# A change to a kernel

A Trainium2 kernel in raw Bass. Each change is traced through the code before it is run; then its result is given, and at the end why.

## The inputs

From the reference program:

~~~python
kernel_name = 'mk_gnn_preln_d2_gnn_r16_56b960'
~~~

The reference program's inputs, by name, type and shape:

~~~text
x: float32 [6250, 256]
src: int32 [100000]
dst: int32 [100000]
edge_weight1: float32 [100000, 1]
node_vec1: float32 [6250, 1]
L0_gnn_Wq: float32 [256, 256]
L0_gnn_bq: float32 [256]
L0_gnn_Wk: float32 [256, 256]
L0_gnn_bk: float32 [256]
L0_gnn_Wv: float32 [256, 256]
L0_gnn_bv: float32 [256]
L1_gnn_att_w1: float32 [513, 256]
L1_gnn_att_b1: float32 [256]
L1_gnn_att_w2: float32 [256, 1]
L1_gnn_att_b2: float32 [1]
L1_gnn_mlp_w1: float32 [256, 256]
L1_gnn_mlp_b1: float32 [256]
L1_gnn_mlp_w2: float32 [256, 256]
L1_gnn_mlp_b2: float32 [256]
~~~

## The kernel

This version passes the check below. Parts that the changes do not touch are left out, as marked.

~~~python
import itertools
import math
from contextlib import ExitStack
import concourse.bass as bass
from concourse import mybir
F32 = mybir.dt.float32
BF16 = mybir.dt.bfloat16
I32 = mybir.dt.int32
I16 = mybir.dt.int16
ALU = mybir.AluOpType
ACT = mybir.ActivationFunctionType
AX = mybir.AxisListType
# ... lines 13 to 19 left out
NB = -(-NODES // ROWS)
# ... lines 21 to 41 left out
    def wait(self, back=0):
# ... lines 43 to 45 left out
class Stage(ExitStack):
# ... lines 47 to 53 left out
    def gather_sem(self, m, name):
        return m.ctx.enter_context(self.nc.semaphore(f"{self.tag}_{name}"))
# ... lines 56 to 96 left out
RT = -(-ET // P)
FULL = ET // P
WORD = 13
TOP = 1 << 17
LOW, HIGH = 7, 17
LEVELS = range(LOW + 1, HIGH + 1)
WIDE = 1 << (HIGH - LOW)
N_SUB = LOW * (LOW + 1) // 2 + sum(level for level in LEVELS)
PART = (1 << 16) // ROWS
assert all((n + 1) * PART >> 16 == n // ROWS for n in range(NP_))
assert NP_ <= 1 << WORD and ET <= WIDE and RT == SCOL and RT * P <= WIDE
def turn_sign(level, t):
    b, last = t >> (level - LOW), (ET - 1) >> (level - LOW)
    return 1.0 if b % 2 == 1 or b == last else -1.0
def fill_signs(nc, m, pool, put):
# ... lines 112 to 117 left out
    for level in LEVELS:
        row, size = m.sign[:, level - LOW - 1, :], 1 << (level - LOW)
        want = [turn_sign(level - 1, t) * turn_sign(level, t) for t in range(ET)]
# ... lines 121 to 127 left out
        for _, run in itertools.groupby(enumerate(odd), lambda it: (it[1] - it[0], want[it[1]])):
# ... lines 129 to 138 left out
assert ROUNDS * RB == NB
class Products:
    HALF = RB // 2
    STATS = ((0, 4), (4, 8), (8, 12), (12, 16), (16, 20), (20, 20), (20, 23), (23, 26), (26, 28), (28, 30))
    UNITS = 7
    def __init__(self, nc, m, ctx):
# ... lines 145 to 147 left out
        self.nc, self.m, self.done, self.unit_at = nc, m, 0, 0
        slots, at = m.first_slots, [m.sign_words]
# ... lines 150 to 155 left out
        self.eps, m.odd, m.lane_i = take(1), take(1), take(1).bitcast(I32)
        assert at[0] <= FIRST_SLOT
        at[0] = FIRST_SLOT
        self.rows = take(2 * self.HALF * 2 * DIM).rearrange("p (n b d) -> p n b d", n=2, b=self.HALF)
# ... lines 160 to 162 left out
        assert at[0] <= slots.shape[1]
# ... lines 164 to 180 left out
        for rows in STRIPES:
# ... lines 182 to 190 left out
        for rows in STRIPES:
            sp.dma_start(to[rows], self.rows[rows, h % 2]).then_inc(self.rows_out[h % 2], 16)
    def sync_vectors(self, sp):
        m = self.m
        for n, b in enumerate((m.in_bq, m.in_bv, m.in_bk)):
            sp.dma_start(self.vec[32 * n:32 * n + 32, :], b.rearrange("(p c) -> p c", c=8)).then_inc(self.vec_in, 16)
    def sync_weights(self, sp):
        m = self.m
        for n, w in enumerate((m.in_wq, m.in_wv, m.in_wk)):
# ... lines 200 to 208 left out
        V, parts = self.nc.vector, self.parts
# ... lines 210 to 227 left out
        V = self.nc.vector
# ... lines 229 to 246 left out
    def tensor(self, pe, count):
        for n in range(self.done, self.done + count):
            if n == 0:
                pe.wait_ge(self.w_in, 48)
                pe.wait_ge(self.bias_in, 16)
                self.turn(pe, 0)
                self.turn(pe, 1)
            pe.wait_ge(self.evac, n + 1)
            if n:
                pe.wait_ge(self.qv_out, n)
            self.product(self.pj[:, 0, 0:DIM], n, 0)
            self.product(self.pj[:, 0, DIM:2 * DIM], n, 1).then_inc(self.qv, 1)
            if n:
                pe.wait_ge(self.k_out, n)
            self.product(self.pj[:, 1, 0:DIM], n, 2).then_inc(self.k, 1)
            if n + 2 < NB:
                self.turn(pe, n + 2)
        self.done += count
        assert self.done <= NB
    def stats(self, act, g, first, last):
        A, stat = self.nc.scalar, self.stat
        for s in range(first, last):
# ... lines 269 to 279 left out
            elif kind == 1:
# ... lines 281 to 291 left out
                if b == 0:
                    act.wait_ge(self.norm_in, g + 1)
                A.activation(row, row, ACT.Relu, scale=stat(g, 4)[:, b:b + 1], bias=stat(g, 5)[:, b:b + 1]).then_inc(self.normed, 1)
    def evacuate(self, act, n):
        act.wait_ge(self.turned, n + 1)
        if n >= 4:
            act.wait_ge(self.k, n - 3)
        self.nc.scalar.copy(self.hT[:, n % 4].rearrange("p c n -> p (c n)"), self.pt[:, n % 2, 0:2 * P]).then_inc(self.evac, 1)
    def scalar_first(self, act):
        self.stats(act, 0, 0, 3 * RB)
        self.evacuate(act, 0)
    def scalar(self, act, count):
        A = self.nc.scalar
        for u in range(self.unit_at, self.unit_at + count):
            n, part = divmod(u, self.UNITS)
            if part == 0:
                if n + 1 < NB:
                    self.evacuate(act, n + 1)
            elif part <= 4:
                g, j = n // RB + 1, n % RB
                first, last = self.STATS[j]
                if g < ROUNDS and first + part - 1 < last:
                    self.stats(act, g, first + part - 1, first + part)
            elif part == 5:
                h, b = divmod(n, self.HALF)
                act.wait_ge(self.qv, n + 1)
                if b == 0 and h >= 2:
                    act.wait_ge(self.rows_out[h % 2], 32 * (h // 2))
                A.copy(self.rows[:, h % 2, b, :], self.pj[:, 0, :]).then_inc(self.qv_out, 1)
            else:
                act.wait_ge(self.k, n + 1)
                A.copy(self.m.keys[:, n * AW:n * AW + DIM], self.pj[:, 1, 0:DIM]).then_inc(self.k_out, 1)
        self.unit_at += count
        assert self.unit_at <= NB * self.UNITS
class Order:
    def __init__(self, nc, m, ctx, tag, key_in, other_in, weighed, e):
        sb = lambda n, s, d: ctx.enter_context(nc.sbuf_tensor(f"{tag}_{n}", s, d))
        sem = lambda n: ctx.sem(f"{tag}_{n}")
        self.key_in, self.other_in, self.weighed, self.e = key_in, other_in, weighed, e
        self.W = 2 if weighed else 1
        SC = steps_cols(SPAN)
        if weighed:
            self.blkT, self.offT = m.late_blk[0:SC, :], m.late_off[0:SC, :]
        else:
            self.blkT, self.offT = sb("blkT", [SC, P], F32), sb("offT", [SC, P], I16)
        self.blk_i, self.tile_i = sb("blk_i", [P, RT], I32), sb("tile_i", [P, SC], I32)
        tail = m.low_tail.shape[1]
        self.stp = sb("stp", [P, 6, RT], F32) if weighed else m.low_tail[:, tail - 6 * RT:tail].rearrange("p (n j) -> p n j", j=RT)
        (self.zeroed, self.loaded, self.dv, self.k_ready, self.k_turned, self.listed, self.stored, self.ready, self.summed, self.cut,
         self.turned, self.spread_out, self.placed) = (sem(n) for n in (
             "zeroed", "loaded", "dve", "k_ready", "k_turned", "listed", "stored", "ready", "summed", "cut", "turned", "spread_out",
             "placed"))
        self.got_in = ctx.gather_sem(m, f"{tag}_got_in")
        if weighed:
            self.lines_out, self.lk_out = m.late_lines, m.late_near
            self.near_no = m.late_no
            self.wv, self.w_copied, self.w_moved, self.w_turned = (sem(n) for n in ("dve_w", "w_copied", "w_moved", "w_turned"))
        else:
# ... lines 350 to 359 stand in the diff
        sb = lambda n, s, d: ctx.enter_context(nc.sbuf_tensor(f"sort_{n}", s, d))
        pb = lambda n, s: ctx.enter_context(nc.psum_tensor(f"sort_{n}", s, F32))
        sem = ctx.sem
        guest = Products(nc, m, ctx)
        D = Order(nc, m, ctx, "by_dst", m.in_dst, m.in_src, False, by_dst)
        S = Order(nc, m, ctx, "by_src", m.in_src, m.in_dst, True, by_src)
        SC, N = steps_cols(SPAN), steps_cols(SPAN) * P * SPAN * P
        row_i = sb("row_i", [P, 2, RT, P], I32)
        kr = [sb(f"kr{n}", [P, RT * P], F32) for n in range(2)]
        kc = [sb(f"kc{n}", [P, WIDE], F32) for n in range(2)]
        wr = [sb(f"wr{n}", [P, RT * P], F32) for n in range(2)]
        wc = [sb(f"wc{n}", [P, WIDE], F32) for n in range(2)]
        mask = sb("mask", [P, 2, WIDE // 2], I32)
        lane_i = m.lane_i
        junk = m.low_tail[:, 3 * DIM // 2:3 * DIM // 2 + ET // SPAN]
        assert 3 * DIM // 2 + ET // SPAN + 6 * RT <= m.low_tail.shape[1]
        got_all = m.late_got
        part_i = sb("part_i", [P, 2, SC, SPAN, P], I32)
        spread = part_i.rearrange("p n j i e -> p (n j i e)")[:, 0:RT * P].bitcast(F32).rearrange("p (j e) -> p j e", e=P)
        part = sb("part", [P, 2, SC, SPAN, P], F32)
        scol_dst = sb("scol", [P, SC * P * SPAN * 2], I32)
        scol_src = guest.x.rearrange("p n b d -> p (n b d)")[:, 0:SC * P * SPAN * 3].bitcast(I32)
# ... lines 382 to 388 stand in the diff
        rows = lambda ap: ap.rearrange("p (j e) -> p j e", e=P)
        flat = lambda t: t.rearrange("p b n -> p (b n)")
        got_of = lambda o: got_all[:, 0:SC * SPAN * o.W * P].rearrange("p (j i w e) -> p j i w e", j=SC, i=SPAN, w=o.W)
        scol_of = lambda o: (scol_src if o is S else scol_dst).rearrange("p (x n) -> p x n", n=1 + o.W)
        with nc.Block() as block:
            @block.sync
            def _(sp):
                def load(o):
                    sp.wait_ge(o.zeroed, 1)
                    for n, src in enumerate((o.key_in, o.other_in)):
                        sp.dma_start(row_i[:, n, 0:FULL, :], src[0:FULL * P, :].rearrange("(j t) e -> t j e", t=P)).then_inc(o.loaded, 16)
                        sp.dma_start(row_i[0:ET - FULL * P, n, FULL, :], src[FULL * P:ET, :]).then_inc(o.loaded, 16)
                def load_weights():
                    sp.wait_ge(w_zeroed, 1)
                    sp.dma_start(rows(wr[0][:, :])[:, 0:FULL, :], m.in_w[0:FULL * P, :].rearrange("(j t) e -> t j e", t=P)).then_inc(S.loaded, 16)
# ... lines 404 to 410 stand in the diff
                def store_offsets(o):
                    sp.wait_ge(o.ready, 3)
                    sp.dma_start(o.e.off.rearrange("o (j s) -> (o j) s", s=P), o.offT[:, :]).then_inc(o.lines_out, 16)
                    sp.dma_start(o.e.blk[0:1, 1:].rearrange("o (j s) -> (o j) s", s=P), o.blkT[:, :]).then_inc(o.lines_out, 16)
                    sp.dma_start(o.e.blk[0:1, 0:1], m.minus[0:1, 0:1]).then_inc(o.lines_out, 16)
                def store_cols(o):
                    sp.wait_ge(o.spread_out, SPAN * (1 + o.W))
                    sp.dma_start(o.e.cols, scol_of(o)).then_inc(o.lines_out, 16)
                load(D)
                guest.sync_vectors(sp)
                guest.load(sp, 0)
                guest.sync_weights(sp)
                guest.load(sp, 1)
                load_weights()
                load(S)
                guest.store(sp, 0)
                guest.load(sp, 2)
                guest.store(sp, 1)
                guest.store(sp, 2)
                store_sorted(D)
                store_offsets(D)
                guest.load(sp, 3)
                sp.wait_ge(D.cut, 1)
                sp.dma_start(D.e.marks[0:1, P:P + N].rearrange("o (j s x) -> s (o j) x", s=P, x=SPAN * P),
                             part[:, 0].rearrange("s j i e -> s j (i e)")).then_inc(D.lk_out, 16)
                sp.dma_start(D.e.marks[0:1, P - 1:P], m.minus[0:1, 0:1]).then_inc(D.lk_out, 16)
                sp.dma_start(D.e.marks[0:1, P + N:P + N + 1], m.minus[0:1, 0:1]).then_inc(D.lk_out, 16)
                sp.wait_ge(D.lk_out, 48)
                for n, first in enumerate((P - 1, P + SPAN * P)):
                    ends = D.e.marks[0:1, first:first + N].rearrange("o (j s x) -> s (o j) x", s=P, x=SPAN * P)
                    sp.dma_start(D.edge[:, n, :], ends[:, :, 0], allow_slow_non_contiguous=True).then_inc(D.edge_in, 16)
                store_cols(D)
                sp.wait_ge(D.penned, 1)
                sp.dma_start(D.e.pens.rearrange("(j s i) n -> s j (i n)", s=P, i=SPAN), D.pens.rearrange("s j i n -> s j (i n)")).then_inc(D.lines_out, 16)
                guest.store(sp, 3)
                guest.store(sp, 4)
                guest.load(sp, 4)
                for h in range(5, NB // guest.HALF - 1):
                    guest.store(sp, h)
                store_sorted(S)
                guest.store(sp, NB // guest.HALF - 1)
                sp.wait_ge(D.lines_out, 16 * 5)
                for h in range(PRE_GROUPS):
                    sp.dma_start(m.at_col[:, h, :, :], D.e.cols[:, h * G:(h + 1) * G, :]).then_inc(m.at_col_in[h], 16)
                store_offsets(S)
                sp.wait_ge(S.cut, 1)
                sp.dma_start(S.e.lk.rearrange("o (j s x) -> s (o j) x", s=P, x=SPAN * P),
                             S.near_no.rearrange("s j i e -> s j (i e)")).then_inc(S.lk_out, 16)
                for j in range(SC):
                    sp.dma_start(S.e.w[0:1, j * SPAN * P * P:(j + 1) * SPAN * P * P].rearrange("o (s i n) -> s (o i) n", i=SPAN, n=P),
                                 got_of(S)[:, j, :, 1, :].bitcast(F32)).then_inc(S.lines_out, 16)
                store_cols(S)
            @block.vector
            def _(dve):
                V = nc.vector
                ln_of = {D: Links(dve, D.dv), S: Links(dve, S.dv)}
                lw = Links(dve, S.wv)
                sm_of = {o: Small(dve, V, ln) for o, ln in ln_of.items()}
                V.memset(row_i[:, :, FULL, :], 0).then_inc(D.zeroed, 1)
                V.memset(wr[0][:, FULL * P:RT * P], 0.0).then_inc(w_zeroed, 1)
                for t in kc:
                    ln_of[D].mark(V.memset(t[:, ET:WIDE], BIG))
# ... lines 473 to 482 left out
                def pack(o):
                    ln = ln_of[o]
                    dve.wait_ge(o.loaded, 32 * (1 + o.W))
                    ln.mark(V.tensor_scalar(row_i[:, 0], row_i[:, 0], float(TOP), None, ALU.add))
                    ln.wait()
                    ln.mark(V.tensor_single_scalar(row_i[:, 0], row_i[:, 0], WORD, ALU.logical_shift_left))
# ... lines 489 to 491 left out
                    ln.mark(V.tensor_scalar(rows(kr[0][:, :]), row_i[:, 0].bitcast(F32), m.odd[:, 0:1], None, ALU.mult))
                def network(o, between):
                    ln, at = ln_of[o], [0]
                    def exchange(k, w, lo, hi, pairs, halves=None):
# ... lines 496 to 498 left out
                        if o.weighed:
# ... lines 500 to 503 left out
                        if o.weighed:
                            ln.wait(2)
                            dve.wait_ge(o.w_copied, at[0])
                            if halves:
                                both = swap.unsqueeze(2).to_broadcast([P, pairs[0], 2, pairs[1]])
                                V.copy_predicated(halves(w[b]), both, halves(w[a])[:, :, ::-1, :]).then_inc(S.wv, 2)
                                lw.n += 2
                            else:
                                lw.mark(V.copy_predicated(lo(w[b]), swap, hi(w[a])))
                                lw.mark(V.copy_predicated(hi(w[b]), swap, lo(w[a])))
                        between(at[0])
                    def in_halves(t, end):
                        a, b = at[0] % 2, (at[0] + 1) % 2
                        at[0] += 1
                        ln.wait()
                        done = []
                        for u, v in HALVES:
                            pair = lambda n: t[n][:, u * P:min(v * P, end)].rearrange("p (b s) -> p b s", s=2)
                            ln.mark(V.tensor_tensor(pair(b)[:, :, 0:1], pair(a)[:, :, 0:1], pair(a)[:, :, 1:2], ALU.min))
                            ln.mark(V.tensor_tensor(pair(b)[:, :, 1:2], pair(a)[:, :, 0:1], pair(a)[:, :, 1:2], ALU.max))
                            done.append(ln.n)
                        halves_done.append(done)
                        between(at[0])
                    def in_rows(size, mirrored):
                        half = size // 2
                        view = lambda t: t[:, :].rearrange("p (b s) -> p b s", s=size)
                        hi = lambda t: view(t)[:, :, half:size][:, :, ::-1] if mirrored else view(t)[:, :, half:size]
                        halves = None if mirrored else lambda t: t[:, :].rearrange("p (b v s) -> p b v s", v=2, s=half)
                        exchange(kr, wr, lambda t: view(t)[:, :, 0:half], hi, (RT * P // size, half), halves)
                    def in_cols(d):
                        blocks = -(-ET // (2 * d))
                        view = lambda t: t[:, 0:blocks * 2 * d].rearrange("p (b s) -> p b s", s=2 * d)
                        halves = lambda t: t[:, 0:blocks * 2 * d].rearrange("p (b v s) -> p b v s", v=2, s=d)
                        exchange(kc, wc, lambda t: view(t)[:, :, 0:d], lambda t: view(t)[:, :, d:2 * d], (blocks, d), halves)
                    for level in range(1, LOW + 1):
                        in_rows(1 << level, True)
                        for q in range(level - 1, 0, -1):
                            in_rows(1 << q, False)
                    turn = 0
                    dve.wait_ge(signed, 1)
                    if not o.weighed:
                        halves_done.append([ln.n, ln.n])
                    for level in LEVELS:
                        b = at[0] % 2
                        if o.weighed:
                            ln.wait()
                            dve.sem_inc(o.k_ready, 1)
                        for half, (u, v) in enumerate(HALVES):
                            dve.wait_ge(o.k_turned, 2 * turn + half + 1)
                            n = min(v * P, ET) - u * P
                            ln.mark(V.tensor_tensor(kc[b][:, u * P:u * P + n], pk[:, half, 0:n], m.sign[:, level - LOW - 1, u * P:u * P + n], ALU.mult))
                        turn += 1
                        for q in range(level - LOW - 1, 0, -1):
                            in_cols(1 << q)
                        if o.weighed:
                            in_cols(1)
                            ln.wait()
                            dve.sem_inc(o.k_ready, 1)
                        else:
                            in_halves(kc, ET)
                        b = at[0] % 2
                        for half, (u, v) in enumerate(HALVES):
# ... lines 566 to 578 stand in the diff
                    dve.sem_inc(o.listed, 1)
                def finish(o, step):
                    ln, sm, stp, blk_i = ln_of[o], sm_of[o], o.stp, o.blk_i
# ... lines 582 to 588 stand in the diff
                        sm.do(V.scalar_tensor_tensor(stp[:, 5, :], blk_i[:, :], 0.0, stp[:, 4, :], ALU.add, ALU.add))
                        sm.tt(spread[:, :, :], m.ident[:, :].unsqueeze(1).to_broadcast([P, RT, P]), bcast(stp[:, 5, :], P), ALU.mult)
                        dve.sem_inc(o.ready, 1)
                    elif step == 1:
                        dve.wait_ge(o.summed, 1)
                        firsts = flat(ps)[:, SPAN:ET:SPAN]
                        for j in range(SC):
                            ln.mark(V.tensor_scalar(junk[:, 1:ET // SPAN], firsts, m.step_no[:, j:j + 1], 0.0, ALU.is_le, ALU.add,
                                                    accum_out=tile[:, j:j + 1]))
                            ln.wait()
                        sm.do(V.tensor_copy(o.tile_i[:, :], tile))
                        dve.sem_inc(o.ready, 1)
                        sm.tt(block, m.step_no[:, 0:SC], tile, ALU.subtract)
                        sm.ts(lift, block, float(ROWS), float(TOP), ALU.mult, ALU.add)
                        sm.ts(off, block, float(NB - 1), float(o.e.stride), ALU.min, ALU.mult)
                        dve.sem_inc(o.placed, 1)
                    elif step == 2:
                        dve.wait_ge(o.summed, 2)
                        ln.mark(V.tensor_copy(o.offT[:, :], ps[0:SC, 0, 0:P]))
                        ln.mark(V.tensor_copy(o.blkT[:, :], ps[0:SC, 0, P:2 * P]))
                        ln.wait()
                        dve.sem_inc(o.ready, 1)
                    elif step == 3:
                        dve.wait_ge(o.got_in, 16 * SC)
                        if o is S:
                            dve.wait_ge(D.lk_out, 48)
                        ln.mark(V.tensor_single_scalar(part_i[:, 0], got[:, :, :, 0, :], WORD, ALU.logical_shift_right))
                        ln.mark(V.tensor_single_scalar(part_i[:, 1], got[:, :, :, 0, :], (1 << WORD) - 1, ALU.bitwise_and))
                        ln.wait(1)
                        lift_all = bcast(lift, SPAN * P)
                        join = lambda t: t.rearrange("s j i e -> s j (i e)")
                        ln.mark(V.tensor_tensor(join(part[:, 0]), join(part_i[:, 0]), lift_all, ALU.subtract))
                        ln.wait(1)
                        ln.mark(V.tensor_copy(part[:, 1], part_i[:, 1]))
                        if o.weighed:
                            ln.wait(1)
                            ln.mark(V.tensor_copy(o.near_no[:, :, :, :], part[:, 0]))
                        ln.wait()
                        dve.sem_inc(o.cut, 1)
                    elif step == 4:
                        if o is S:
                            dve.wait_ge(D.lines_out, 16 * 5)
                        cols_of = lambda n: scol[:, :, n].rearrange("e (x i) -> e x i", i=SPAN)
                        for i in range(SPAN):
                            dve.wait_ge(o.turned, i + 1)
                            V.tensor_copy(cols_of(1)[:, :, i].bitcast(F32), place(pk, SPAN, i, SC)).then_inc(o.spread_out, 1)
                        for i in range(SPAN):
                            dve.wait_ge(o.turned, SPAN + i + 1)
                            V.tensor_copy(cols_of(0)[:, :, i], place(ps, SPAN, i, SC)).then_inc(o.spread_out, 1)
                        if o.weighed:
                            for i in range(SPAN):
                                dve.wait_ge(o.turned, 2 * SPAN + i + 1)
                                V.tensor_copy(cols_of(2)[:, :, i].bitcast(F32), place(guest.pj, SPAN, i, SC)).then_inc(o.spread_out, 1)
                        else:
                            dve.wait_ge(o.spread_out, 2 * SPAN)
                    else:
                        dve.wait_ge(o.edge_in, 32)
                        lk, last, pens = part[:, 0], P - 1, o.pens
# ... lines 647 to 649 left out
                        ln.mark(V.tensor_tensor(pens[:, :, 0, 0], lk[:, :, 0, 0], prev, NE))
                        ln.mark(V.tensor_tensor(pens[:, :, 1, 0], lk[:, :, 1, 0], lk[:, :, 0, last], NE))
                        ln.mark(V.tensor_tensor(pens[:, :, 0, P], lk[:, :, 1, 0], lk[:, :, 0, last], NE))
                        ln.mark(V.tensor_tensor(pens[:, :, 1, P], lk[:, :, 1, last], after, NE))
                        ln.mark(V.tensor_tensor(pens[:, :, 0, P + 1], lk[:, :, 0, last], prev, NE))
                        ln.mark(V.tensor_tensor(pens[:, :, 1, P + 1], lk[:, :, 1, last], lk[:, :, 0, last], NE))
                        ln.mark(V.tensor_tensor(pens[:, :, 0, P + 2], lk[:, :, 0, 0], lk[:, :, 1, 0], NE))
                        ln.mark(V.tensor_tensor(pens[:, :, 1, P + 2], lk[:, :, 1, 0], after, NE))
                        ln.mark(V.tensor_copy(pens[:, :, :, P + 3], lk[:, :, :, 0]))
                        ln.wait()
                        sm.ts(pens[:, :, :, 0:P + 3], pens[:, :, :, 0:P + 3], -BIG, None, ALU.mult)
                        dve.sem_inc(o.penned, 1)
                def between_dst(s):
                    if s == 3:
                        guest.split_bias(dve)
                    if s == FIRST - LOW:
                        guest.vector(dve, 0)
                    if s == sub_of(11, LOW - 2):
                        guest.vector(dve, 1)
                    if s == sub_of(16, LOW // 2):
                        guest.vector(dve, 2)
                def between_src(s):
                    if s in FINISH_AT:
                        finish(D, FINISH_AT[s])
                    if s == sub_of(8, 1):
                        guest.vector(dve, 3)
                    if s == sub_of(13, 1 - (13 - LOW)):
                        guest.vector(dve, 4)
                pack(D)
                ln_of[D].wait()
                V.memset(row_i[:, :, FULL, :], 0).then_inc(S.zeroed, 1)
                network(D, between_dst)
                finish(D, 0)
                pack(S)
                dve.wait_ge(D.stored, 32)
                network(S, between_src)
                for step in range(5):
                    finish(S, step)
            @block.tensor
            def _(pe):
                T = nc.tensor
                def turn(o, n):
                    to_cols = n % 2 == 0
                    done = FIRST + sum(level - LOW for level in LEVELS[0:(n + 1) // 2]) + LOW * (n // 2)
                    a = done % 2
                    if o.weighed:
                        pe.wait_ge(o.k_ready, n + 1)
                    for half, (u, v) in enumerate(HALVES):
                        if not o.weighed:
                            pe.wait_ge(o.dv, halves_done[n][half])
                        for j in range(u, v):
                            last = T.transpose(pk[:, half, (j - u) * P:(j - u + 1) * P], (kr if to_cols else kc)[a][:, j * P:(j + 1) * P], m.ident[:, :])
                        last.then_inc(o.k_turned, 1)
                    if o.weighed:
                        pe.wait_ge(o.wv, 2 * done)
                        for half, (u, v) in enumerate(HALVES):
                            for j in range(u, v):
                                last = T.transpose(pw[:, half, (j - u) * P:(j - u + 1) * P], (wr if to_cols else wc)[a][:, j * P:(j + 1) * P], m.ident[:, :])
# ... lines 708 to 713 stand in the diff
                def offsets(o):
                    pe.wait_ge(o.placed, 1)
                    T.transpose(ps[0:SC, 0, 0:P], o.stp[:, 3, 0:SC], m.ident[:, :])
                    T.transpose(ps[0:SC, 0, P:2 * P], o.stp[:, 1, 0:SC], m.ident[:, :]).then_inc(o.summed, 1)
                def turn_parts(o, to, rows_of):
                    for i in range(SPAN):
                        spot = place(to, SPAN, i, SC)
                        for j in range(SC):
                            last = T.transpose(spot[:, j * P:(j + 1) * P], rows_of(j, i), m.ident[:, :])
                        last.then_inc(o.turned, 1)
                def all_parts(o):
                    pe.wait_ge(o.cut, 1)
                    turn_parts(o, pk, lambda j, i: part[:, 0, j, i, :])
                    pe.wait_ge(o.ready, 3)
                    turn_parts(o, ps, lambda j, i: part[:, 1, j, i, :])
                    if o.weighed:
                        pe.wait_ge(guest.qv_out, NB)
                        pe.wait_ge(guest.k_out, NB)
                        turn_parts(o, guest.pj, lambda j, i: got_of(o)[:, j, i, 1, :].bitcast(F32))
                for n in range(2 * len(LEVELS)):
                    turn(D, n)
                    guest.tensor(pe, DST_ROWS if n % 2 else DST_COLS[n // 2])
                sums(D)
                offsets(D)
                guest.tensor(pe, SRC_FIRST[0])
                all_parts(D)
# ... lines 740 to 746 stand in the diff
                all_parts(S)
            @block.scalar
            def _(act):
                A = nc.scalar
                lm = Links(act, S.w_moved)
                def copy(w, n, s):
                    act.wait_ge(S.wv, 2 * s)
                    A.copy(w[(s + 1) % 2][:, 0:n], w[s % 2][:, 0:n]).then_inc(S.w_copied, 1)
                def move(w, n, s, turn):
                    for half, (u, v) in enumerate(HALVES):
                        act.wait_ge(S.w_turned, 2 * turn + half + 1)
                        size = min(v * P, n) - u * P
                        lm.mark(A.copy(w[s % 2][:, u * P:u * P + size], pw[:, half, 0:size]))
                    lm.wait()
                guest.scalar_first(act)
                guest.scalar(act, guest.UNITS * (sum(DST_COLS) + DST_ROWS * len(LEVELS)))
                act.wait_ge(S.loaded, 32 * (1 + S.W))
                for s in range(FIRST):
                    copy(wr, RT * P, s)
                    guest.scalar(act, ACT_FIRST[s])
                s = FIRST
                for level in LEVELS:
                    n = level - LOW - 1
                    move(wc, ET, s, 2 * n)
# ... lines 771 to 787 stand in the diff
                pool.sem_inc(signed, 1)
                for o in (D, S):
                    pool.wait_ge(o.stored, 32 * o.W)
                    pool.wait_ge(o.ready, 2)
                    pool.sem_inc(m.nothing, 1)
                    for j in range(SC):
                        pool.indirect_dma_start(out=got_of(o)[:, j].rearrange("p i w e -> p (i w e)"), out_offset=None,
                                                in_=o.e.rec.rearrange("(u i) w e -> u (i w e)", i=SPAN),
                                                in_offset=bass.IndirectOffsetOnAxis(ap=o.tile_i[:, j:j + 1], axis=0)).then_inc(o.got_in, 16)
                pool.wait_ge(guest.k_out, NB)
                guest.all_stored(pool)
                for h in range(PRE_GROUPS):
                    pool.wait_ge(m.at_col_in[h], 16)
                    pool.sem_inc(m.nothing, 1)
                    for k in range(min(G, PRE - h * G)):
                        at = h * FIRST_SLOT + k * 2 * DIM
                        pool.indirect_dma_start(out=m.first_slots[:, at:at + 2 * DIM], out_offset=None, in_=m.d_qv,
                                                in_offset=bass.IndirectOffsetOnAxis(ap=m.at_col[:, h, k, 0:1], axis=0)).then_inc(m.at_got[h], 16)
def sub_of(level, done):
    return LOW * (LOW + 1) // 2 + sum(k for k in LEVELS if k < level) + level - LOW + done
def place(psum, span, i, SC):
    return psum.rearrange("p b n -> p (b n)")[:, i * 512:i * 512 + SC * P]
def arcosh(nc, ops, ask_sqrt, ask_ln, t, w):
    z, a, r, ln1, q, q2, s = w[1:8]
    ops.ts(a, t, 1.0, None, ALU.subtract)
    ops.ts(r, t, 1.0, None, ALU.add)
    ops.tt(r, r, a, ALU.mult)
    ask_sqrt(r, r)
    ops.tt(z, a, r, ALU.add)
    ask_ln(ln1, z)
    ops.ts(q, z, 2.0, None, ALU.add)
    ops.recip(q, q)
    ops.tt(q, q, z, ALU.mult)
    ops.tt(q2, q, q, ALU.mult)
    ops.ts(s, q2, 2.0 / 7, 2.0 / 5, ALU.mult, ALU.add)
    ops.tt(s, s, q2, ALU.mult)
    ops.ts(s, s, 2.0 / 3, None, ALU.add)
    ops.tt(s, s, q2, ALU.mult)
    ops.ts(s, s, 2.0, None, ALU.add)
    ops.tt(s, s, q, ALU.mult)
    ops.tt(s, s, ln1, ALU.subtract)
    ops.ts(a, z, 0.25, None, ALU.is_lt)
    ops.tt(s, s, a, ALU.mult)
    ops.tt(w[0], s, ln1, ALU.add)
class Small:
    def __init__(self, eng, ns, ln):
        self.eng, self.ns, self.ln = eng, ns, ln
    def do(self, ins):
        self.ln.mark(ins)
        self.ln.wait()
    def ts(self, out, a, s1, s2, op0, op1=None):
        if op1 is None:
            self.do(self.ns.tensor_scalar(out, a, s1, None, op0))
        else:
            self.do(self.ns.tensor_scalar(out, a, s1, s2, op0, op1))
    def tt(self, out, a, b, op):
        self.do(self.ns.tensor_tensor(out, a, b, op))
    def recip(self, out, a):
        self.do(self.ns.reciprocal(out, a))
def mid_stage(nc, m):
    with Stage(nc, "mid") as ctx:
# ... lines 849 to 877 left out
        with nc.Block() as block:
# ... lines 879 to 912 left out
            def _(dve):
# ... lines 914 to 948 left out
                def means(g):
                    if not exists(g):
                        return
                    sm.do(V.tensor_reduce(S_(0), x_of(g), axis=AX.X, op=ALU.add))
# ... lines 953 to 967 left out
                def node_terms(g):
# ... lines 969 to 971 left out
                    sm.do(V.tensor_copy(m.kept_h0[:, at], hm[:, g % 2, :, 0]))
# ... lines 973 to 987 left out
                def grow(g):
# ... lines 989 to 1001 left out
                    sm.do(V.scalar_tensor_tensor(SER, SER, 2.0 / 3, QQ, ALU.add, ALU.mult))
                    sm.do(V.scalar_tensor_tensor(SER, SER, 2.0, Q_, ALU.add, ALU.mult))
                def settle(g):
# ... lines 1005 to 1008 left out
                    sm.do(V.scalar_tensor_tensor(SER, Z_, 0.25, SER, ALU.is_lt, ALU.mult))
# ... lines 1010 to 1147 left out
def fin_stage(nc, m):
    with Stage(nc, "fin") as ctx:
# ... lines 1150 to 1187 left out
        with nc.Block() as block:
            @block.sync
            def _(sp):
                for n, b in enumerate((m.in_mb1, m.in_mb2)):
# ... lines 1192 to 1196 left out
                for n, w in enumerate((m.in_mw1, m.in_mw2)):
# ... lines 1198 to 1486 left out
assert ET % SPAN == 0 and WINDOWS * WSTEPS == SUPER * SPAN and AROUNDS * BODY == AGROUPS and WG == 2
# ... lines 1488 to 1516 left out
def attention(nc, m, edges):
    with Stage(nc, "at") as ctx:
# ... lines 1519 to 1553 left out
        (c_in, made, hotT_in, hot_in, z_in, kx_in, mixed, scored, weighed, out_in, summed, t1_in, ran, ended, m1_in, carried, m2_in,
         came_in, topped, cleared, readied, taken, t2_in, m3_in, far_rows, far_cols, p_in, fac_in, rescaled) = (sem(n) for n in (
             "c_in", "made", "hotT_in", "hot_in", "z_in", "kx_in", "mixed", "scored", "weighed", "out_in", "summed", "t1_in", "ran",
# ... lines 1557 to 1563 left out
        with nc.Block() as block:
            @block.sync
            def _(sp):
                def fetch_col(t):
                    if not t.exists() or t.static and t.n < PRE_GROUPS:
                        return
                    if t.plus(-COLS).exists():
                        sp.wait_ge(hot_in, t.plus(-COLS).n + 1)
                        sp.wait_ge(weighed, 2 * t.plus(-COLS).n + 2)
# ... lines 1573 to 1594 left out
            def _(pool):
                def gather_rows(t):
# ... lines 1597 to 1604 left out
                    for k in range(done, G):
                        if k % (G // 2) == 0 and t.plus(-RING).exists():
                            pool.wait_ge(weighed, 2 * t.plus(-RING).n + 1 + k // (G // 2))
                            pool.sem_inc(m.nothing, 1)
                        pool.indirect_dma_start(out=ring[t.slot][:, k, :], out_offset=None, in_=m.d_qv,
                                                in_offset=bass.IndirectOffsetOnAxis(ap=col[:, t.h, k, 0:1], axis=0)).then_inc(got[t.slot], 16)
                each_turn(pool, gather_rows, 0)
            @block.tensor
            def _(pe):
# ... lines 1614 to 1632 left out
                def sums(t, p):
# ... lines 1634 to 1638 left out
                    if p % 2 == 0:
                        pe.wait_ge(weighed, 2 * t.n + p // 2 + 1)
                    if p >= 2:
                        pe.wait_ge(summed, t.n * SG + p - 1)
                    elif t.plus(-1).exists():
# ... lines 1644 to 1683 left out
            def _(act):
# ... lines 1685 to 1704 left out
                def weights(w):
# ... lines 1706 to 1708 left out
                    if w.plus(-BODY).exists():
                        act.wait_ge(weighed, 2 * (w.plus(-BODY).n + WG))
# ... lines 1711 to 1730 left out
            def _(dve):
                V = nc.vector
                halves = m.ident[:, :].rearrange("p (k h) -> p k h", h=HEADS)
                V.tensor_reduce(pick[:, :], halves, axis=AX.X, op=ALU.add).then_inc(made, 1)
                V.tensor_reduce(sel[:, :], halves.rearrange("p k h -> p h k"), axis=AX.X, op=ALU.add).then_inc(made, 1)
# ... lines 1736 to 1744 left out
                def weigh(t, half):
# ... lines 1746 to 1753 left out
                    V.tensor_tensor(pv[:, t.h % 2, k, :, 0:DH], ring[t.slot][:, k, DIM:2 * DIM].rearrange("p k (h d) -> p k h d", d=DH),
                                    pw[:, t.wslot, k0:k0 + G // 2, :].unsqueeze(3).to_broadcast([P, G // 2, HEADS, DH]), ALU.mult).then_inc(weighed, 1)
# ... lines 1756 to 1772 left out
                def score(t, half):
# ... lines 1774 to 1780 left out
                    V.tensor_reduce(sc[:, k0:k0 + G // 2, :].rearrange("p k h -> p (k h)"), prod[:, k, :].rearrange("p k (h d) -> p (k h) d", d=DH),
                                    axis=AX.X, op=ALU.add).then_inc(scored, 1)
# ... lines 1783 to 1847 left out
class PoolSmall(Small):
# ... lines 1849 to 1851 left out
    def do(self, ins):
        self.ln.mark(ins)
        self.ln.wait()
        self.eng.sem_inc(self.m.nothing, 1)
XB = DIM + 2
XW = XB + DIM
def messages(nc, m, edges):
    with Stage(nc, "ms") as ctx:
# ... lines 1860 to 1866 left out
        def rest_of_area(n):
            rest[0] += n
            assert rest[0] <= m.area.shape[1] - 2 * NB
# ... lines 1870 to 1879 left out
        DD, Q, E, A, R, ROOT, U, NN, EX, Z, LN, S, OWN = (work[:, v, :] for v in range(13))
# ... lines 1881 to 1915 left out
        with nc.Block() as block:
# ... lines 1917 to 1949 left out
            def _(pool):
# ... lines 1951 to 1955 left out
                def gather(t, p, k):
# ... lines 1957 to 1964 left out
                    pool.indirect_dma_start(out=far_rows(t, p)[:, k, :], out_offset=None, in_=m.d_xr,
                                            in_offset=bass.IndirectOffsetOnAxis(ap=col[:, t.h, SPAN * p + k, 0:1], axis=0)).then_inc(got[far_slot(t, p)], 16)
# ... lines 1967 to 1969 left out
                def finish_and_gather(w, t):
# ... lines 1971 to 2005 left out
                    assert ln.n == PER, ln.n
# ... lines 2007 to 2131 left out
            def _(dve):
# ... lines 2133 to 2180 left out
                def angles(w):
# ... lines 2182 to 2213 left out
                    assert ln.n == PER, (ln.n, PER)
# ... lines 2215 to 2256 left out
def program(nc, ins, out):
# ... lines 2258 to 2261 left out
    with ExitStack() as ctx:
# ... lines 2263 to 2269 left out
        m.nothing = ctx.enter_context(nc.semaphore("nothing"))
# ... lines 2271 to 2276 left out
        m.ms_col = sb("col", [P, BODY, G, 3], I32)
# ... lines 2278 to 2283 left out
        with ExitStack() as early:
# ... lines 2285 to 2287 left out
            m.sign_words = len(LEVELS) * ET // 2
            m.sign = m.first_slots[:, 0:m.sign_words].bitcast(BF16).rearrange("p (l t) -> p l t", t=ET)
            m.first_x = sb_early("first_x", [P, 2, RB, DIM])
            m.late_got, m.late_no = sb_early("late_got", [P, SC * SPAN * 2 * P], I32), sb_early("late_no", [P, SC, SPAN, P], I16)
            m.late_blk, m.late_off = sb_early("late_blk", [SC, P]), sb_early("late_off", [SC, P], I16)
            consts(nc, m)
            for tag, e, weighed, span, stride in (("by_dst", by_dst, False, SPAN, AW), ("by_src", by_src, True, SPAN, TW)):
                W, steps = 2 if weighed else 1, steps_cols(span) * P
                e.stride = stride
                e.rec = dr(f"{tag}_rec", (ET, W, P), I32)
                e.cols, e.off = dr(f"{tag}_edge_cols", (P, steps * span, 1 + W), I32), dr(f"{tag}_block_at", (1, steps), I16)
                e.blk = dr(f"{tag}_block", (1, 1 + steps))
                if weighed:
# ... lines 2301 to 2313 left out
def kernel(**inputs):
# ... lines 2315 to 2320 left out
    for name in _INS:
# ... lines 2322 to 2324 left out
        elif name in ("src", "dst"):
            a = _np.concatenate([a, _np.full(ET * P - EDGES, PAD_NODE, a.dtype)]).reshape(ET, P)
        elif name == "edge_weight1":
# ... lines 2328 to 2331 left out
    for i, (shape, dtype) in enumerate(_OUTS):
# ... lines 2333 to 2337 left out
~~~

## The check

Each version is built for the chip and then run in the instruction-level simulator with its race detector on. The run must end, and the outputs must be finite and agree with the reference within bounds. A version can fail by a data race, a semaphore race, a deadlock, NaN or inf, wrong values, a read of memory that it has not written, or a refusal by the build. The simulator fills memory that was never written with NaN and refuses most reads of bytes that still belong to an earlier tile.

## Change 1, to the kernel above

~~~diff
--- before.py
+++ after.py
@@ -350,10 +350,10 @@
             self.edge, self.pens = sb("edge", [P, 2, SC], F32), sb("pens", [P, SC, SPAN, PEN], F32)
             self.edge_in, self.penned, self.lines_out, self.lk_out = (sem(n) for n in ("edge_in", "penned", "lines_out", "lk_out"))
 DST_COLS, DST_ROWS = (0, 0, 1, 1, 1, 1, 1, 1, 1, 1), 1
-SRC_FIRST, SRC_COLS, SRC_ROWS = (1, 6), (0, 0, 0, 0, 0, 1, 1, 1, 1, 1), 2
+SRC_FIRST, SRC_COLS, SRC_ROWS = (1, 6), (0, 0, 0, 0, 0, 1, 1, 1, 1, 3), (2, 2, 2, 2, 2, 2, 2, 2, 2, 0)
 ACT_FIRST = (1, 1, 1, 1, 1, 0, 2, 2, 2, 1, 0, 0, 2, 3, 2, 2, 3, 2, 2, 3, 2, 2, 3, 2, 2, 3, 2, 2)
 ACT_ROWS = (2, 2, 1, 2, 3, 2, 0)
-ACT_COLS_FULL = (2, 2, 2, 1, 0, 2)
+ACT_COLS_FULL, ACT_COLS_LAST = (2, 2, 2, 1, 0, 2), (2, 2, 2, 1, 0, 2, 3, 3, 2, 2)
 FINISH_AT = {1: 1, 2: 2, 5: 3, 7: 4, 9: 5}
 def sort_both(nc, m, by_dst, by_src):
     with Stage(nc, "sorts") as ctx:
@@ -382,7 +382,8 @@
         pk, pw = pb("pk", [P, 2, 512]), pb("pw", [P, 2, 512])
         ps = pw
         put, signed, made, w_zeroed = sem("put"), sem("signed"), sem("made"), sem("w_zeroed")
-        END = N_SUB % 2
+        SUBS = {D: N_SUB, S: N_SUB - LOW}
+        END = {o: n % 2 for o, n in SUBS.items()}
         FIRST = LOW * (LOW + 1) // 2
         HALVES = ((0, 4), (4, RT))
         halves_done = []
@@ -404,7 +405,9 @@
                     sp.dma_start(rows(wr[0][:, :])[0:ET - FULL * P, FULL, :], m.in_w[FULL * P:ET, :]).then_inc(S.loaded, 16)
                 def store_sorted(o):
                     sp.wait_ge(o.listed, 1)
-                    for n, sorted_ in enumerate((kr[END], wr[END])[0:o.W]):
+                    if o.weighed:
+                        sp.wait_ge(S.w_moved, 4 * len(LEVELS))
+                    for n, sorted_ in enumerate((kr[END[o]], wr[END[o]])[0:o.W]):
                         bits = rows(sorted_[:, :]).bitcast(I32)
                         sp.dma_start(o.e.rec[0:FULL * P, n].rearrange("(j t) e -> t j e", t=P), bits[:, 0:FULL, :]).then_inc(o.stored, 16)
                         sp.dma_start(o.e.rec[FULL * P:ET, n], bits[0:ET - FULL * P, FULL, :]).then_inc(o.stored, 16)
@@ -566,13 +569,15 @@
                             dve.wait_ge(o.k_turned, 2 * turn + half + 1)
                             ln.mark(V.tensor_copy(kr[b][:, u * P:v * P], pk[:, half, 0:(v - u) * P]))
                         turn += 1
+                        if o.weighed and level == HIGH:
+                            break
                         for q in range(LOW, 1, -1):
                             in_rows(1 << q, False)
                         if o.weighed or level == HIGH:
                             in_rows(2, False)
                         else:
                             in_halves(kr, RT * P)
-                    assert at[0] == N_SUB
+                    assert at[0] == SUBS[o]
                     ln.wait()
                     if o.weighed:
                         lw.wait()
@@ -582,7 +587,8 @@
                     tile, block, lift, off = (stp[:, j, 0:SC] for j in range(4))
                     got, scol = got_of(o), scol_of(o)
                     if step == 0:
-                        sm.do(V.tensor_single_scalar(blk_i[:, :], rows(kr[END][:, :])[:, :, 0].bitcast(I32), WORD, ALU.logical_shift_right))
+                        sm.do(V.tensor_reduce(stp[:, 5, :], rows(kr[END[o]][:, :]), axis=AX.X, op=ALU.min))
+                        sm.do(V.tensor_single_scalar(blk_i[:, :], stp[:, 5, :].bitcast(I32), WORD, ALU.logical_shift_right))
                         sm.ts(blk_i[:, :], blk_i[:, :], 1.0 - TOP, float(PART), ALU.add, ALU.mult)
                         sm.ts(stp[:, 4, :], m.step_no[:, 0:RT], 1.0 / SPAN, None, ALU.mult)
                         sm.do(V.tensor_single_scalar(blk_i[:, :], blk_i[:, :], 16, ALU.logical_shift_right))
@@ -708,6 +714,8 @@
                             last.then_inc(o.w_turned, 1)
                 def sums(o):
                     pe.wait_ge(o.ready, 1)
+                    if o.weighed:
+                        pe.wait_ge(o.w_moved, 4 * len(LEVELS))
                     for j in range(RT):
                         last = T.matmul(ps[:, j // 4, (j % 4) * P:(j % 4 + 1) * P], m.ones[:, :], spread[:, j, :], start=True, stop=True)
                     last.then_inc(o.summed, 1)
@@ -740,7 +748,7 @@
                 guest.tensor(pe, SRC_FIRST[1])
                 for n in range(2 * len(LEVELS)):
                     turn(S, n)
-                    guest.tensor(pe, SRC_ROWS if n % 2 else SRC_COLS[n // 2])
+                    guest.tensor(pe, SRC_ROWS[n // 2] if n % 2 else SRC_COLS[n // 2])
                 assert guest.done == NB
                 sums(S)
                 offsets(S)
@@ -771,17 +779,21 @@
                     for q in range(level - LOW):
                         copy(wc, ET, s)
                         s += 1
-                        if SRC_COLS[n]:
+                        if level == HIGH:
+                            guest.scalar(act, ACT_COLS_LAST[q])
+                        elif SRC_COLS[n]:
                             guest.scalar(act, ACT_COLS_FULL[q] if q < len(ACT_COLS_FULL) else 0)
                         elif q == 0 and n:
                             guest.scalar(act, 2)
                     move(wr, RT * P, s, 2 * n + 1)
+                    if level == HIGH:
+                        break
                     for q in range(LOW):
                         copy(wr, RT * P, s)
                         s += 1
                         guest.scalar(act, ACT_ROWS[q])
-                guest.scalar(act, 2)
-                assert s == N_SUB and guest.unit_at == NB * guest.UNITS
+                guest.scalar(act, NB * guest.UNITS - guest.unit_at)
+                assert s == SUBS[S]
             @block.gpsimd
             def _(pool):
                 fill_signs(nc, m, pool, put)
~~~

### Trace

1. The hunks, in order.
   - Schedule constants: `SRC_COLS` ends in 3, `SRC_ROWS` becomes a tuple, `ACT_COLS_LAST` is new.
   - `SUBS` and `END` become per-order dicts.
   - `store_sorted` adds a wait on `S.w_moved` and indexes `kr`/`wr` by `END[o]`.
   - `network` breaks after the last turn to rows for S and changes its assertion.
   - `finish` step 0 inserts a `tensor_reduce` min from `kr` into `stp[:, 5, :]`, and reads the block from it.
   - PE `sums` waits for `w_moved` before writing `ps` (= `pw`).
   - The PE guest call indexes `SRC_ROWS`.
   - The ScalarE loop changes its guest units, breaks at HIGH, and issues the remainder at the end.

2. Parities. `LEVELS` is 8..17, so `N_SUB` = 28 + 125 = 153, and S has 146. `END` is 1 for D and 0 for S.
   - In the S network, level 17 starts with `at` = 28 + 45 + 63 = 136. Ten column substeps give 146, so `b` = 0 and the keys land in `kr[0]`.
   - On ScalarE, `s` = 146 at `move(wr, RT * P, s, 2 * n + 1)`, so the weights land in `wr[0]`.
   - PE `turn(S, 19)` computes 28 + 55 + 63 = 146, so it reads `kc[0]` and `wc[0]`. Its `wv` wait is 292; DVE makes 2 per exchange, 292 in all.
   - `assert at[0] == SUBS[o]` holds for S at 146 and for D at 153. All parities agree.

3. Are the weights complete when stored? `listed` no longer covers the last writer of `wr`, because that writer is now ScalarE.
   - `move` marks two copies, twice a level, ten levels: 40. The new wait is `4 * len(LEVELS)` = 40, the total, so no smaller set of increments can meet it.
   - The increments sit on the copies themselves. `lw.wait()` before `listed` covers the predicated copies, and `ln.wait()` covers the two key copies.
   - The pool gather waits for `o.stored` at 64, four DMAs of 16, which includes the weights. Closed.

4. Does PE overwrite `pw` while ScalarE still reads it? `ps = pw`, and `sums(S)` writes those banks. The old cover was a DVE chain through later `w_copied` waits, which the break removes.
   - The Trainium skill's PSUM page makes a TensorE write beside a ScalarE read of one bank and quadrant an error, so an order is required.
   - The added `pe.wait_ge(o.w_moved, 4 * len(LEVELS))` stands before the first matmul and supplies it. ScalarE's last move waits only for `w_turned`, which PE issued earlier, so there is no cycle.
   - DVE reads `ps` only after `summed`. `pk` is reused after `cut`, behind the finished key copies.

5. Is `kr[0]` or `wr[0]` free at the last turn? The earlier PE readers were in turn 18. DVE waited for `k_turned`, and ScalarE for `w_turned`, before the level-17 column work. The final writes therefore follow those reads. No later write to either buffer is printed.

6. Guest totals. PE before the S levels: 8 + 10 + 1 + 6 = 25. The old S levels gave 5 + 20 = 25, so NB = 50. The new ones give 4 + 3 + 18 = 25; `SRC_ROWS` has ten entries. `assert guest.done == NB` holds.
   - ScalarE: 18 × 7 = 126, plus `ACT_FIRST` = 49, gives 175. Levels n = 0..8 give 12 + 4·14 + 4·21 = 152, so 327.
   - `ACT_COLS_LAST` has ten entries for q = 0..9 with sum 19, giving 346. The remainder is 4, for 350 in all.

7. Can the three-in-a-row `guest.tensor(pe, 3)` before `turn(S, 19)` deadlock? Up to turn 18 both schedules are unchanged, with PE at 47 products and ScalarE at 327 units.
   - Product 47 needs `evac` 48 (unit 322, done) and `qv_out`, `k_out` 47 (units 327, 328). ScalarE runs those at q = 0. They need `qv` and `k` 47, already given by product 46.
   - q = 1 runs 329 and 330: evacuation of 48 needs `turned` 49, given after product 46. q = 2 and 3 reach unit 333; q = 4 issues none.
   - q = 5 runs 334 and 335, which need `qv` and `k` 48 from product 47. That product has all its inputs.
   - q = 6 starts at 336: evacuation of 49 needs `turned` 50, which PE issues after product 47. Product 48 needs `evac` 49 and `qv_out`, `k_out` 48; all are met.
   - q = 7 ends at 341, needing `qv` 49 from product 48. q = 8 runs 342, needing `k` 49, and 343, where no evacuation exists. Product 49 needs `evac` 50, `qv_out` 49, `k_out` 49: met.
   - q = 9 ends at 346. The units left are 346..349, which need `qv` and `k` 50, available.
   - Meanwhile each `copy` waits for `wv` of the previous exchange, and that exchange waits only for `w_copied`. Neither needs PE inside the level. The chain ends, so there is no deadlock.

8. Does SP join a cycle? `store_sorted(S)` now waits for ScalarE's last move. ScalarE's last `rows_out` wait is at n = 45, h = 9 (RB = 10 from the ten `STATS` entries), value 128 = 32·4, from stores 1, 3, 5, 7. Those precede `store_sorted(S)` on SP. Store 9 comes after it and waits on guest output that ScalarE produces regardless. Closed.

9. Is `guest.x`, aliased by `scol_src`, still in use when `finish(S, 4)` writes it? S's `turned` comes from PE after all 50 products, each behind an evacuation, and ScalarE's statistics precede those. `guest.pj` is guarded by `qv_out` and `k_out` at NB. Closed.

10. The new reduce. Input is `rows(kr[END[o]])`, [P, RT, P] fp32 in SBUF; output [P, RT] fp32. It is a free-axis reduction, legal on VectorE. `sm.do` waits for it before the bitcast read, which matters because the skill's Vector page denies that DRAIN makes a same-engine read-after-write safe.
    - Are the bits kept? Keys are `(TOP + node) << 13 | other`, from 2^30 up: positive normal floats whose order equals integer order, and min selects a value without rounding.
    - Signs: at level 17, `b` equals `last` = 0, so `turn_sign` is 1.0 and the keys are positive again. For D the row is sorted, so min equals the old first element.
    - Trailing lanes at j = FULL hold BIG, written by the `kc` memset, so nothing is unwritten. `stp[:, 5]` is rewritten later in the same step, so no new lifetime opens in `low_tail`.

11. Do skipped row substeps give wrong values? After the column merges of level 17, each row of 128 holds exactly its rank set, only unordered inside. The seven dropped substeps permute within rows.
    - Tile starts use row minima, which are unchanged. `near_no`, `other` and the weight travel together: key and weight undergo the same permutation and transposes, and `rec` stores both with the same e.
    - Neighbour comparisons (`pens`, `marks`, `edge`) exist only for D, which stays fully sorted. The message stage's use of `S.e.lk` is in left-out lines. The printed per-edge S outputs are local number, column and weight, with nothing comparing adjacent entries. Only summation order would change.

12. Weighing. The riskiest access is PE's write to `ps` after ScalarE's last read of `pw`, closed by the new `w_moved` wait at 40; the store of `wr[0]` is closed by the same count. The guest schedule closes by hand at every trip. What remains is an order dependence in the unseen message stage, with no printed sign of one. The forecast is a pass.

Verdict before the run: it passes the check (chance of passing: 88 in 100).

### Result

The version passed the check. It also gave the right result on a Trainium2 chip.

## Why change 1 passed

A near version failed with a data race:

~~~text
PsumBankConflict: PSUM bank conflict (core 0): PE WRITE(sort_pw) and the earlier Activation READ(sort_pw) both use PSUM bank 6, partitions 0-31, and nothing orders them: the earlier instruction is Activation instruction #493 and engine PE is only synchronized with Activation instructions through #492.
Prior Instruction I-4544 : ACT TensorCopy wait:S[sorts_by_src_w_turned]>=39 out=[dt.float32@sort_wr0_set:[[896, 128], [1, 512]]] in=[dt.float32@sort_pw_set:[[1024, 128], [1, 512]]]  update:S[sorts_by_src_w_moved]++1
[cut]
~~~

From that version to this one:

~~~diff
--- before.py
+++ after.py
@@ -715,4 +715,6 @@
                 def sums(o):
                     pe.wait_ge(o.ready, 1)
+                    if o.weighed:
+                        pe.wait_ge(o.w_moved, 4 * len(LEVELS))
                     for j in range(RT):
                         last = T.matmul(ps[:, j // 4, (j % 4) * P:(j % 4 + 1) * P], m.ones[:, :], spread[:, j, :], start=True, stop=True)
~~~

ScalarE's last `move(wr, RT * P, s, 2 * n + 1)` is the last reader of `pw` before `sums(S)`, and `ps = pw` gives `sums(S)` the same PSUM. Before the change, seven more `copy` calls followed that move. DVE waited for each in `dve.wait_ge(o.w_copied, at[0])` before it could raise `ready`, so `pe.wait_ge(o.ready, 1)` covered the read. `if o.weighed and level == HIGH: break` removes this chain. Then `ready` only says that the DVE work is done.

The near version lacks only the two lines in `sums`. Its message names a PE write to `sort_pw` against a ScalarE read in bank 6, partitions 0-31. That read waits for `w_turned` at 39 = 2·19 + 0 + 1, the first half of the last move, and PE is synchronized only through the Activation instruction before it.

`pe.wait_ge(o.w_moved, 4 * len(LEVELS))` waits for 40: two copies, two moves a level, ten levels. That is every increment, each attached to its copy, so no earlier subset can satisfy it. The rule is in the message and in the Trainium skill's PSUM page: two engines on one bank and quadrant must be ordered, and the chip does not arbitrate. The near version on a chip: not run.

The trace in hindsight. The forecast was right. Step 4 decided it: it found the removed `w_copied` chain and the wait that replaces it. Step 3's total of 40 recounts correctly.

Step 7 has one loose count and one slip. "`q = 9` ends at 346" holds only for `unit_at`: the last unit it runs is 345. "346..349, which need `qv` and `k` 50" is false for 346 and 347, which are statistics parts; only 348 and 349 wait. The no-deadlock finding stands.

Step 7 took product inputs from `turn`, whose waits are left out. Step 11 left the message stage open, its lines being left out too. The pass, in the simulator and separately on the chip, settles both doubts for this version: the run ends, and unordered rows of `S` give results within bounds.

To carry over. When the tail of a loop shared by several engines is cut, find which instruction is now the last reader of each PSUM bank that the next phase reuses. Check that a chain of waits from that reader to the writer remains, or that the writer waits for that reader's full count, since a later engine's semaphore may have covered it only through the steps removed.
